# A change to a kernel

A Trainium2 kernel in Tile for eight cores. Each change is traced through the code before it is run; then its result is given, and at the end why.

## The inputs

From the reference program:

~~~python
kernel_name = 'mk_cond_seq_d1_seqx_r4_319652'
~~~

The reference program's inputs, by name, type and shape, before any split over the cores:

~~~text
x: bfloat16 [2, 1024, 256]
cond_1024: bfloat16 [2, 256]
L0_cond_ln1_w: bfloat16 [256]
L0_cond_ln1_b: bfloat16 [256]
L0_cond_ln2_w: bfloat16 [256]
L0_cond_ln2_b: bfloat16 [256]
L0_cond_wq: bfloat16 [256, 256]
L0_cond_bq: bfloat16 [256]
L0_cond_wk: bfloat16 [256, 256]
L0_cond_bk: bfloat16 [256]
L0_cond_wv: bfloat16 [256, 256]
L0_cond_bv: bfloat16 [256]
L0_cond_wo: bfloat16 [256, 256]
L0_cond_bo: bfloat16 [256]
L0_cond_wt_attn: bfloat16 [256, 512]
L0_cond_bt_attn: bfloat16 [512]
L0_cond_wt_ffn: bfloat16 [256, 512]
L0_cond_bt_ffn: bfloat16 [512]
L0_cond_w1: bfloat16 [256, 1024]
L0_cond_b1: bfloat16 [1024]
L0_cond_w2: bfloat16 [1024, 256]
L0_cond_b2: bfloat16 [256]
~~~

## The kernel

This version passes the check below. Lines that stand in the diff are not repeated here, as marked.

~~~python
from concourse import bass, mybir, masks
F32 = mybir.dt.float32
BF = mybir.dt.bfloat16
# ... lines 4 to 12 stand in the diff
        "cond_1024": ("core_a", None),
    }
def kernel(tc, ins, outs):
    nc = tc.nc
    L = {k[len("L0_cond_"):]: v for k, v in ins.items() if k.startswith("L0_cond_")}
    x, cond, out = ins["x"], ins["cond_1024"], outs[0]
    sp, act, pool, dve, pe = nc.sync, nc.scalar, nc.gpsimd, nc.vector, nc.tensor
# ... lines 20 to 27 stand in the diff
    ):
        def bank(p, name, dt=F32):
            n = (512 if dt == F32 else 1024) * (2 if p is psT else 1)
            t = p.tile([128, n], dt, name=name, tag="T" if p is psT else "S" if p is psS else "O")
            return t[:, 0:512]
        xt = cp.tile([128, 4, 2, 256], BF, name="xt")
        for i in range(2):
            sp.dma_start(
                out=xt[:, 2 * i:2 * i + 2],
                in_=x[0, i * 512:(i + 1) * 512, :].rearrange("(b p t) d -> p b t d", b=2, t=2),
            )
        def cols(eng, ap, n, name):
            t = cp.tile([128, n], BF, name=name)
            eng.dma_start(out=t[:], in_=ap.rearrange("(c p) -> p c", p=128))
            return t
        def wload(eng, ap, kt, f, name):
            t = cp.tile([128, kt, f], BF, name=name)
            eng.dma_start(out=t[:], in_=ap.rearrange("(c p) f -> p c f", p=128))
            return t
        def bcast(eng, ap, name):
            t = cp.tile([128, 256], BF, name=name)
            eng.dma_start(out=t[:], in_=ap.rearrange("(o f) -> o f", o=1).broadcast_to([128, 256]))
            return t
        wk = wload(sp, L["wk"], 2, 256, "wk")
        cT = cols(sp, cond[0, :], 2, "cT")
        wta = wload(sp, L["wt_attn"], 2, 512, "wta")
        wq = wload(sp, L["wq"], 2, 256, "wq")
        bta = cols(sp, L["bt_attn"], 4, "bta")
        l1w = cols(sp, L["ln1_w"], 2, "l1w")
        l1b = cols(sp, L["ln1_b"], 2, "l1b")
        bqp = cp.tile([128, 3, 2, 64], BF, name="bqp")
        dve.memset(bqp[:], 0.0)
        sp.dma_start(out=bqp[0:1, 0:2, :, 0:48], in_=L["bq"][0:192].rearrange("(o t r p) -> o t r p", o=1, t=2, r=2))
        sp.dma_start(out=bqp[0:1, 2, :, 0:32], in_=L["bq"][192:256].rearrange("(o r p) -> o r p", o=1, r=2))
        wv = wload(sp, L["wv"], 2, 256, "wv")
        pid = sp.partition_id()
        qb = pid % 4
        xr = cp.tile([128, 2, 256], BF, name="xr")
        sp.dma_start(out=xr[:], in_=x[0, bass.ds(qb * 256, 256), :].rearrange("(p t) d -> p t d", t=2))
        wo = wload(sp, L["wo"], 2, 256, "wo")
        bvc = cols(sp, L["bv"], 2, "bvc")
        bo = bcast(sp, L["bo"], "bo")
        b2 = bcast(sp, L["b2"], "b2")
        wtf = wload(sp, L["wt_ffn"], 2, 512, "wtf")
        btf = cols(sp, L["bt_ffn"], 4, "btf")
        l2w = cols(sp, L["ln2_w"], 2, "l2w")
        l2b = cols(sp, L["ln2_b"], 2, "l2b")
        w1 = wload(sp, L["w1"], 2, 1024, "w1")
        b1r = cp.tile([128, 1024], BF, name="b1r")
        onesq = cp.tile([128, 128], BF, name="onesq")
        w2 = wload(sp, L["w2"], 8, 256, "w2")
        b1c = cols(sp, L["b1"], 8, "b1c")
        mhalf = cp.tile([128, 4], F32, name="mhalf")
        dve.memset(mhalf[:], -0.5)
        junk = cp.tile([128, 4], F32, name="junk")
        act.activation(junk[:], mhalf[:], ACTF.Exp)
        mask1f = cp.tile([128, 3], F32, name="mask1f")
        dve.memset(mask1f[:], 1.0)
        onecol = cp.tile([128, 1], F32, name="onecol")
        dve.memset(onecol[:], 1.0)
        ident = cp.tile([128, 128], BF, name="ident")
        masks.make_identity(nc, ident[:])
        for r in range(2):
            m = mask1f[64 * r:64 * r + 64]
            pool.affine_select(out=m, in_=m, compare_op=ALU.is_ge, fill=0.0, base=0, pattern=[[-16, 3]],
                               channel_multiplier=1)
            pool.affine_select(out=m, in_=m, compare_op=ALU.is_ge, fill=0.0, base=15, pattern=[[16, 3]],
                               channel_multiplier=-1)
            o = onecol[64 * r:64 * r + 64]
            pool.affine_select(out=o, in_=o, compare_op=ALU.is_equal, fill=0.0, base=-48, pattern=[[0, 1]],
                               channel_multiplier=1)
        mask1 = cp.tile([128, 3], BF, name="mask1")
        pool.tensor_copy(mask1[:], mask1f[:])
        wkp = cp.tile([128, 2, 3, 2, 64], BF, name="wkp")
        dve.memset(wkp[:], 0.0)
        wqp = cp.tile([128, 2, 3, 2, 64], BF, name="wqp")
        dve.memset(wqp[:], 0.0)
        for wp_, w_ in ((wkp, wk), (wqp, wq)):
            for k in range(2):
                act.copy(wp_[:, k, 0:2, :, 0:48], w_[:, k, 0:192].rearrange("p (t r c) -> p t r c", t=2, r=2))
                act.copy(wp_[:, k, 2, :, 0:32], w_[:, k, 192:256].rearrange("p (r c) -> p r c", r=2))
        e0 = cp.tile([128, 256], BF, name="e0")
        pool.memset(e0[:], 0.0)
        pool.memset(e0[0:1, :], 1.0)
        pool.memset(b1r[:], 0.0)
        pool.memset(onesq[:], 1.0)
        xw = cp.tile([128, 512], BF, name="xw")
        dve.memset(xw[:], 0.0)
        V = cp.tile([128, 8, 16, 32], BF, name="V")
# ... lines 117 to 123 stand in the diff
            pe.matmul(ps[:, 0:4], lhsT=ident[:], rhs=bt[:], start=True, stop=False, skip_group_check=True)
            for c in range(4):
                for k in range(2):
                    pe.matmul(ps[:, c:c + 1], lhsT=wt[:, k, c * 128:(c + 1) * 128], rhs=cT[:, k:k + 1],
                              start=False, stop=(k == 1), skip_group_check=True)
            A = cp.tile([128, 2], F32, name="A" + name)
            C = cp.tile([128, 2], F32, name="C" + name)
            dve.scalar_tensor_tensor(C[:], in0=ps[:, 2:4], scalar=1.0, in1=lb[:], op0=ALU.add, op1=ALU.mult)
            dve.scalar_tensor_tensor(A[:], in0=ps[:, 2:4], scalar=1.0, in1=lw[:], op0=ALU.add, op1=ALU.mult)
            dve.tensor_tensor(C[:], ps[:, 0:2], C[:], op=ALU.add)
            return A, C
        st1 = cp.tile([128, 8, 6], F32, name="st1")
        mv1 = cp.tile([128, 8, 2], F32, name="mv1")
        ve1 = [cp.tile([128, 4], F32, name=f"ve1{b}") for b in range(3)]
        rs1 = [cp.tile([128, 4], F32, name=f"rs1{b}") for b in range(3)]
        nm1 = [cp.tile([128, 4], F32, name=f"nm1{b}") for b in range(3)]
        BATCH = [(0, 4), (4, 6), (6, 8)]
        def bn(j):
            dve.bn_stats(st1[:, j], xt[:, j // 2, j % 2])
        def aggr(b):
            j0, j1 = BATCH[b]
            for j in range(j0, j1):
                dve.bn_aggr(mv1[:, j], st1[:, j])
            n = j1 - j0
            dve.tensor_scalar(ve1[b][:, 0:n], mv1[:, j0:j1, 1], 1e-5, None, op0=ALU.add)
            pool.tensor_tensor(rs1[b][:, 0:n], ve1[b][:, 0:n], mhalf[:, 0:n], op=ALU.pow)
        def negm(b):
            j0, j1 = BATCH[b]
            dve.scalar_tensor_tensor(nm1[b][:, 0:j1 - j0], in0=mv1[:, j0:j1, 0], scalar=-1.0,
                                     in1=rs1[b][:, 0:j1 - j0], op0=ALU.mult, op1=ALU.mult)
        def zs(j, eng):
            b = 0 if j < 4 else j // 2 - 1
            i = j - BATCH[b][0]
            z, xj = zt[:, j // 2, j % 2], xt[:, j // 2, j % 2]
            if eng is dve:
                dve.tensor_scalar(z, xj, mv1[:, j, 0:1], rs1[b][:, i:i + 1], op0=ALU.subtract, op1=ALU.mult)
            else:
                act.activation(z, xj, ACTF.Identity, scale=rs1[b][:, i:i + 1], bias=nm1[b][:, i:i + 1])
        qoff = [None]
        xnT = cp.tile([128, 2, 1024], BF, name="xnT")
        zt = cp.tile([128, 4, 2, 256], BF, name="zt")
        def warm(n, p=None):
            ps = bank(p or psT, "ps_w")
            for _ in range(n):
                pe.matmul(ps[:], lhsT=ident[:], rhs=xw[:], start=True, stop=True)
        def xpose(i):
            pss = []
            for d in range(2):
                ps = bank(psT if i and d else psS, "ps_t", BF)
                for j in range(4):
                    pe.transpose(ps[:, j * 128:(j + 1) * 128], zt[:, 2 * i + j // 2, j % 2, d * 128:(d + 1) * 128],
                                 ident[:])
                pss.append(ps)
            return pss
        def xevac(i, ps, d, eng, c0=0, c1=512):
            o = xnT[:, d, i * 512 + c0:i * 512 + c1]
            if eng is dve:
                dve.tensor_scalar(o, ps[:, c0:c1], A1[:, d:d + 1], C1[:, d:d + 1], op0=ALU.mult, op1=ALU.add)
            else:
                act.activation(o, ps[:, c0:c1], ACTF.Identity, scale=A1[:, d:d + 1], bias=C1[:, d:d + 1])
        PAIRS = [(t, i) for t in range(3) for i in range(3 if t < 2 else 2)]
        def head_of(p, r):
# ... lines 186 to 192 stand in the diff
            o = KT[t][:, c * 512:(c + 1) * 512]
            if eng is act:
                act.activation(o, ps[:], ACTF.Identity, bias=onecol[:])
            else:
                dve.tensor_scalar(o, ps[:], onecol[:], None, op0=ALU.add)
        def emit_q(t, ps=None):
            ps = bank(psT, "ps_q") if ps is None else ps
            pe.matmul(ps[:, 0:256], lhsT=bqp[:, t].rearrange("p r c -> p (r c)"), rhs=e0[:], start=True, stop=False)
            for k in range(2):
                pe.matmul(ps[:, 0:256], lhsT=wqp[:, k, t].rearrange("p r c -> p (r c)"),
                          rhs=xnT[:, k, bass.ds(qoff[0], 256)], start=False, stop=(k == 1))
            return ps
        def evac_q(t, i, ps, eng):
            p = 3 * t + i
            if eng is dve:
# ... lines 208 to 284 stand in the diff
                          start=(first and kt == 0), stop=(last and kt == 3), skip_group_check=True)
        st_ = {}
        b1f = cp.tile([128, 8], F32, name="b1f")
        def prep_b1():
            pool.tensor_copy(b1f[:], b1c[:])
            sp.dma_start(out=b1r[0:1, :], in_=L["b1"].rearrange("(o f) -> o f", o=1))
        def prep_tail():
            bvb = cp.tile([128, 2, 128], BF, name="bvb")
            pool.tensor_copy(bvb[:], bvc[:].unsqueeze(2).broadcast_to([128, 2, 128]))
            yield
            st_["A2"], st_["C2"] = condition(wtf, btf, l2w, l2b, "f")
            ps = bank(psS, "ps_b")
            for k in range(2):
                pe.matmul(ps[:, 0:256], lhsT=bvb[:, k, :], rhs=wo[:, k, :], start=(k == 0), stop=(k == 1))
            bw = cp.tile([128, 256], F32, name="bw")
            act.copy(bw[:], ps[:, 0:256])
            yield
            pool.tensor_tensor(bw[:], bw[:], bo[:], op=ALU.add)
            xb = st_["xb"] = cp.tile([128, 2, 256], F32, name="xb")
            for qt in range(2):
                yield
                pool.tensor_tensor(xb[:, qt], xr[:, qt], bw[:], op=ALU.add)
            yield
            st_["xh"] = cp.tile([128, 256], BF, name="xbh")
            pool.tensor_copy(st_["xh"][:], xb[:, 1])
# ... lines 310 to 323 stand in the diff
            b = max(i for i, v in enumerate(HB[qt]) if v <= f0)
            g = HB[qt][b]
            return tl_[qt]["hp"][b][:, (f0 - g) * 128:(f1 - g) * 128]
        def ffn_bias(qt, b):
            if b == 0:
                tl_[qt]["hp"] = [bank(psS, "ps_h") for _ in HB[qt][1:]]
            for f in range(HB[qt][b], HB[qt][b + 1]):
                pe.matmul(hsl(qt, f, f + 1), lhsT=b1r[:, f * 128:(f + 1) * 128],
                          rhs=e0[:, 0:128], start=(f in HB[qt]), stop=False, skip_group_check=True)
        def ffn1(qt, f0, f1):
            D = tl_[qt]
            if f0 == 0:
                D["hT"] = wp.tile([128, 8, 128], BF, name="hT")
                D["hp"] = [bank(psS, "ps_h") for _ in range(2)]
            for f in range(f0, f1):
                c = slice(f * 128, (f + 1) * 128)
                for k in range(2):
                    pe.matmul(hsl(qt, f, f + 1), lhsT=w1[:, k, c],
                              rhs=D["xn2"][:, k, :], start=(f in HB[qt] and k == 0), stop=(f + 1 in HB[qt] and k == 1), skip_group_check=True)
        def gelu(qt, f0, f1):
            D = tl_[qt]
            act.activation(D["hT"][:, f0:f1, :], hsl(qt, f0, f1).rearrange("p (f t) -> p f t", t=128), ACTF.Gelu)
        def gelu1(qt, f):
            act.activation(tl_[qt]["hT"][:, f, :], hsl(qt, f, f + 1), ACTF.Gelu, bias=b1f[:, f:f + 1])
        def ffn2(qt, ps, start):
            D = tl_[qt]
            for f in range(8):
                pe.matmul(ps, lhsT=D["hT"][:, f, :], rhs=w2[:, f, :], start=(start and f == 0), stop=(f == 7),
                          skip_group_check=True)
        def send(qt):
            y = tl_[qt]["y"]
            every = cp.tile([128, 8, 256], BF, name=f"every{qt}")
            with tc.collective(replica_groups=[list(range(8))], shared_outs=[every[:]], sems=1) as cc:
                (recv,) = cc.sems
                inc = cc.remote_dma_broadcast_einops(every[:], y[:], remote_sem=recv, repeat="R p f -> S p R f")
                cc.wait_inc(recv, inc, acquire=[every[:]])
            tl_[qt]["every"] = every
        def store(qt, eng, r0, r1):
            eng.dma_start(out=out.rearrange("b (q p t) d -> t p (b q) d", q=4, t=2)[qt][:, r0:r1],
# ... lines 363 to 407 stand in the diff
                dve.tensor_scalar(xn2[:, d], ps, A2[:, d:d + 1], C2[:, d:d + 1], op0=ALU.mult, op1=ALU.add)
            else:
                act.activation(xn2[:, d], ps, ACTF.Identity, scale=A2[:, d:d + 1], bias=C2[:, d:d + 1])
        def run(g):
            for _ in g:
                pass
        order = {mybir.EngineType.PE, mybir.EngineType.Activation, mybir.EngineType.DVE, mybir.EngineType.Pool}
        with tc.manual_schedule(engines=order):
            warm(8)
            pidp = pe.partition_id()
            qoff[0] = (pidp % 4) * 256
            for j in range(4):
                bn(j)
            aggr(0)
            bn(4)
            bn(5)
            aggr(1)
            bn(6)
            negm(0)
            bn(7)
            aggr(2)
            zs(0, act)
            zs(1, act)
            zs(2, dve)
            negm(1)
            zs(3, act)
            zs(4, dve)
            zs(5, act)
            A1, C1 = condition(wta, bta, l1w, l1b, "a")
            warm(6)
            p0 = xpose(0)
            zs(6, dve)
            zs(7, dve)
            warm(1)
            p1 = xpose(1)
            xevac(0, p0[0], 0, dve)
            xevac(0, p0[1], 1, act)
            xevac(1, p1[0], 0, dve)
            xevac(1, p1[1], 1, act)
            emit_k(0, 0, dve)
            q0 = emit_q(0, bank(psO, "ps_q"))
            evac_q(0, 0, q0, act)
# ... lines 450 to 546 stand in the diff
        def wo_into(ps, last):
# ... lines 548 to 577 stand in the diff
            D["OT"] = wp.tile([128, 2, 128], BF, name="OT")
            dve.tensor_copy(D["OT"][:], ps[:, 0:256])
            for f in range(4):
                gelu1(0, f)
            for f in range(4, 8):
                gelu1(0, f)
            x1p = bank(psS, "ps_x1")
            x1_into(x1p[:, 0:256], [st_["xh"][:], st_["xl"][:]])
            wo_into(x1p[:, 0:256], True)
            y0p = bank(psT, "ps_y")[:, 0:256]
            x1_into(y0p, [tl_[0]["xh"][:], tl_[0]["xl"][:]])
            st = wp.tile([128, 6], F32, name="st2")
            mv = wp.tile([128, 2], F32, name="mv2")
            rs = wp.tile([128, 1], F32, name="rs2")
            ve = wp.tile([128, 1], F32, name="ve2")
            dve.bn_stats(st[:], x1p[:, 0:256])
            dve.bn_aggr(mv[:], st[:])
            dve.tensor_scalar(ve[:], mv[:, 1:2], 1e-5, None, op0=ALU.add)
            pool.tensor_tensor(rs[:], ve[:], mhalf[:, 0:1], op=ALU.pow)
            xc = wp.tile([128, 256], BF, name="xc")
            dve.tensor_scalar(xc[:], x1p[:, 0:256], mv[:, 0:1], None, op0=ALU.subtract)
            y1p = bank(psO, "ps_y1")[:, 0:256]
            ffn2(0, y0p, False)
            y0 = tl_[0]["y"] = cp.tile([128, 256], BF, name="y0")
            act.copy(y0[:], y0p)
            send(0)
            store(0, sp, 0, 4)
            x1_into(y1p, [st_["xh"][:], st_["xl"][:], b2[:]])
            wo_into(y1p, False)
            ffn_bias(1, 0)
            dr = wp.tile([128, 128], BF, name="dr")
            dve.tensor_scalar(dr[:], ident[:], rs[:], None, op0=ALU.mult)
            xn2 = D["xn2"] = wp.tile([128, 2, 128], BF, name="xn2")
            zb = bank(psT, "ps_zt")
            zp = [zb[:, 0:128], zb[:, 128:256]]
            for d in range(2):
                pe.matmul(zp[d][:, 0:128], lhsT=xc[:, d * 128:(d + 1) * 128], rhs=dr[:], start=True, stop=True)
            xn_evac(xn2, 0, zp[0][:, 0:128], dve)
            xn_evac(xn2, 1, zp[1][:, 0:128], act)
            ffn_bias(1, 1)
            ffn_bias(1, 2)
            D["hT"] = wp.tile([128, 8, 128], BF, name="hT")
            for fs, k in (((0, 1, 2), 0), ((0, 1), 1), ((3, 4), 0), ((2, 3, 4), 1), ((5, 6, 7), 0), ((5, 6, 7), 1)):
                for f in fs:
                    pe.matmul(hsl(1, f, f + 1), lhsT=w1[:, k, f * 128:(f + 1) * 128], rhs=xn2[:, k, :], start=False,
                              stop=(f + 1 in HB[1] and k == 1), skip_group_check=True)
                    if k == 1 and f + 1 in HB[1]:
                        gelu(1, HB[1][HB[1].index(f + 1) - 1], f + 1)
            ffn2(1, y1p, False)
            y1 = D["y"] = cp.tile([128, 256], BF, name="y1")
            act.copy(y1[:], y1p)
            store(0, act, 4, 8)
            send(1)
            store(1, sp, 0, 8)
~~~

## The check

Each version is built for the chip and then run in the instruction-level simulator with its race detector on. The run must end, and the outputs must be finite and agree with the reference within bounds. A version can fail by a data race, a semaphore race, a deadlock, NaN or inf, wrong values, a read of memory that it has not written, or a refusal by the build. The simulator fills memory that was never written with NaN and refuses most reads of bytes that still belong to an earlier tile. Tile gives a tile its slot at its first write; tiles of one tag take their slots in the order in which the code first writes them, while other ready work may be reordered; a deadlock over slots is found when the kernel is built. The race detector takes semaphore waits and drains, with what follows from them, as order. Queue order serves between TensorE's matmuls and transposes, except in the row-tile case below; on another engine it does not order a compute instruction's write after an earlier compute instruction's read, whatever the distance. It also counts as data races, when nothing orders them, two engines on one PSUM bank and 32-partition quadrant, reads included; two matmuls from different row tiles of one tiling mode into one bank and quadrant; and two Pool instructions in which different Q7 cores both read or both write the same 16 partitions, the cores being counted from each operand's start partition. A wait on an engine's compute instruction covers its earlier compute instructions. Most reads of SBUF or PSUM bytes last written under another tensor's name are refused, padding included.

## Change 1, to the kernel above

~~~diff
--- before.py
+++ after.py
@@ -4,9 +4,9 @@
 ALU = mybir.AluOpType
 ACTF = mybir.ActivationFunctionType
 AX = mybir.AxisListType
-NG = 6
-ASSIST = {(P, 0) for P in (4, 6, 7, 8, 9, 10, 12, 13)}
-DIAG = (15,)
+DIAG = (0, 1, 2, 3)
+FULL = (14, 15)
+SHIFT, LIM = 64.0, 1e32
 def input_shard_spec():
     return {
         "x": ("core_a", None, None),
@@ -20,8 +20,7 @@
     with (
         tc.sbuf_pool(name="const", bufs=1) as cp,
         tc.sbuf_pool(name="work", bufs=2) as wp,
-        tc.sbuf_pool(name="pt", bufs=12) as ptp,
-        tc.sbuf_pool(name="rt", bufs=3) as rtp,
+        tc.sbuf_pool(name="pt", bufs=20) as ptp,
         tc.psum_pool(name="psS", bufs=3) as psS,
         tc.psum_pool(name="psT", bufs=2) as psT,
         tc.psum_pool(name="psO", bufs=1) as psO,
@@ -117,7 +116,11 @@
         dve.memset(V[:, :, :, 16:32], 0.0)
         dve.memset(V[:, :, :, 16:17], 1.0)
         KT = [cp.tile([128, 1024], BF, name=f"KT{t}") for t in range(3)]
-        QMn = {P: cp.tile([128, 128], BF, name=f"QMn{P}") for P, r in sorted(ASSIST)}
+        nshift = cp.tile([128, 1], F32, name="nshift")
+        dve.memset(nshift[:], -SHIFT)
+        flag = cp.tile([1, 1], mybir.dt.int32, name="flag")
+        lmax = cp.tile([128, 2], F32, name="lmax")
+        over = cp.tile([128, 2], BF, name="over")
         QM = [cp.tile([128, 256], BF, name=f"QM{p}") for p in range(8)]
         def condition(wt, bt, lw, lb, name):
             ps = bank(psT if name == "a" else psS, "ps_c" + name)
@@ -186,7 +189,7 @@
             t, i = PAIRS[p]
             return 6 * t + (3 if t < 2 else 2) * r + i
         def emit_k(t, c, eng):
-            ps = bank(psS if t == 2 else psT, "ps_k")
+            ps = bank(psT if t == 0 else psO, "ps_k")
             for k in range(2):
                 pe.matmul(ps[:], lhsT=wkp[:, k, t].rearrange("p r c -> p (r c)"),
                           rhs=xnT[:, k, c * 512:(c + 1) * 512], start=(k == 0), stop=(k == 1))
@@ -208,77 +211,46 @@
                 dve.tensor_scalar(QM[p][:], ps[:, 0:256], mask1f[:, i:i + 1], None, op0=ALU.mult)
             else:
                 act.activation(QM[p][:], ps[:, 0:256], ACTF.Copy, scale=mask1f[:, i:i + 1])
-            for P, r in ASSIST:
-                if P % 8 == p:
-                    pool.tensor_scalar(QMn[P][64 * r:64 * r + 64, :], QM[p][64 * r:64 * r + 64, (P // 8) * 128:(P // 8 + 1) * 128],
-                                       -1.0, None, op0=ALU.mult)
-        def emit_v(k2, ps=None):
-            ps = bank(psT, "ps_v") if ps is None else ps
+        def emit_v(k2):
+            ps = bank(psO, "ps_v")
             for kk in range(2):
                 for k in range(2):
                     kt = 2 * k2 + kk
                     pe.matmul(ps[:, kk * 256:(kk + 1) * 256], lhsT=xnT[:, k, kt * 128:(kt + 1) * 128], rhs=wv[:, k, :],
                               start=(k == 0), stop=(k == 1))
-            act.copy(V[:, 2 * k2:2 * k2 + 2, :, 0:16], ps[:].rearrange("p (t h d) -> p t h d", t=2, d=16))
+            dve.tensor_copy(V[:, 2 * k2:2 * k2 + 2, :, 0:16], ps[:].rearrange("p (t h d) -> p t h d", t=2, d=16))
         Mn = cp.tile([128, 16, 2, 3], BF, name="Mn")
-        DG, RT = {}, {}
-        dump = cp.tile([128, 512], BF, name="dump")
-        SQ = [(1, 0), (0, 0), (1, 1), (0, 1)]
-        SL = [(1, 0), (1, 1), (0, 0), (0, 1)]
-        TQ = [(1, 0), (0, 0), (1, 1), (0, 1)]
-        def sq(q):
-            return SL[q % 4] if q >= 56 else SQ[q % 4]
-        def s_mm(q):
-            P, (r, c) = q // 4, sq(q)
+        DG = {}
+        def s_mm(P, r, c):
             qt, p = divmod(P, 8)
             rows = slice(64 * r, 64 * r + 64)
             ps = bank(psS, "ps_s")
-            two = (P, r) in ASSIST and c == 0
-            lhsT = QM[p][rows, qt * 128:(qt + 1) * 128]
-            pe.matmul(ps[:], lhsT=lhsT, rhs=KT[PAIRS[p][0]][rows, c * 512:(c + 1) * 512], start=True, stop=not two)
-            if two:
-                pe.matmul(ps[:], lhsT=QMn[P][rows, :], rhs=KT[PAIRS[p][0]][rows, 512:1024], start=False, stop=True)
-            return ps
-        def s_red(q, ps):
-            P, (r, c) = q // 4, sq(q)
-            qt, p = divmod(P, 8)
-            if (P, r) in ASSIST:
-                if c == 0:
-                    RT[P, r] = rtp.tile([128, 512], F32, name="RT")
-                    act.activation(RT[P, r][:], ps[:], ACTF.Relu)
-                    return
-                dve.tensor_tensor_reduce(out=dump[:], in0=ps[:], in1=RT.pop((P, r))[:], scale=-1.0, scalar=3.0e38,
-                                         op0=ALU.add, op1=ALU.min, accum_out=Mn[:, P, r, 2:3])
+            pe.matmul(ps[:], lhsT=QM[p][rows, qt * 128:(qt + 1) * 128],
+                      rhs=KT[PAIRS[p][0]][rows, c * 512:(c + 1) * 512], start=True, stop=True)
+            dve.tensor_reduce(Mn[:, P, r, c:c + 1], ps[:], axis=AX.X, op=ALU.max, negate=True)
+        def s_max(P, r, full, diag):
+            m = Mn[:, P, r, 0:1]
+            if full:
+                m = Mn[:, P, r, 2:3]
+                dve.tensor_scalar(m, Mn[:, P, r, 0:1], Mn[:, P, r, 1:2], None, op0=ALU.min)
+            if diag:
+                DG[P, r] = wp.tile([128, 128], BF, name="dg", tag=f"dg{r}")
+                dve.tensor_scalar(DG[P, r][:], ident[:], m, None, op0=ALU.mult)
             else:
-                dve.tensor_reduce(Mn[:, P, r, c:c + 1], ps[:], axis=AX.X, op=ALU.max, negate=True)
-                if c == 0:
-                    return
-                e = dve if P == 15 else pool
-                e.tensor_scalar(Mn[:, P, r, 2:3], Mn[:, P, r, 0:1], Mn[:, P, r, 1:2], None, op0=ALU.min)
-            if P in DIAG:
-                dg = DG[P, r] = wp.tile([128, 128], BF, name="dg", tag=f"dg{r}")
-                if P == 15:
-                    dve.tensor_scalar(dg[:], ident[:], Mn[:, P, r, 2:3], None, op0=ALU.mult)
-                else:
-                    pool.tensor_tensor(dg[:], ident[:], Mn[:, P, r, 2:3].broadcast_to([128, 128]), op=ALU.mult)
-            else:
-                sp.dma_start(out=QM[p][64 * r + 48:64 * r + 49, qt * 128:(qt + 1) * 128], in_=Mn[:, P, r, 2:3])
-        def t_mm(q, ps, ks):
-            P, (r, c) = q // 4, TQ[q % 4]
+                qt, p = divmod(P, 8)
+                sp.dma_start(out=QM[p][64 * r + 48:64 * r + 49, qt * 128:(qt + 1) * 128], in_=m)
+        def t_mm(P, r, c, ps, kt, diag):
             qt, p = divmod(P, 8)
             rows = slice(64 * r, 64 * r + 64)
-            for kt in ks:
-                pe.matmul(ps[:, kt * 128:(kt + 1) * 128],
-                          lhsT=KT[PAIRS[p][0]][rows, c * 512 + kt * 128:c * 512 + (kt + 1) * 128],
-                          rhs=QM[p][rows, qt * 128:(qt + 1) * 128], start=(P not in DIAG or kt == 0), stop=(P not in DIAG),
-                          skip_group_check=(P in DIAG))
-        def t_diag(q, ps):
-            P, (r, c) = q // 4, TQ[q % 4]
-            pe.matmul(ps[:].rearrange("p (k q) -> p k q", k=4), lhsT=onesq[:],
+            pe.matmul(ps[:, kt * 128:(kt + 1) * 128],
+                      lhsT=KT[PAIRS[p][0]][rows, c * 512 + kt * 128:c * 512 + (kt + 1) * 128],
+                      rhs=QM[p][rows, qt * 128:(qt + 1) * 128], start=(not diag or kt == 0), stop=not diag,
+                      skip_group_check=diag)
+        def t_diag(P, r, ps):
+            pe.matmul(ps.rearrange("p (k q) -> p k q", k=4), lhsT=onesq[:],
                       rhs=DG[P, r][:].unsqueeze(1).broadcast_to([128, 4, 128]), start=False, stop=True,
                       skip_group_check=True)
-        def t_pv(q, PT, O, first=False, last=False):
-            P, (r, c) = q // 4, TQ[q % 4]
+        def t_pv(P, r, c, PT, O, first=False, last=False):
             h = head_of(P % 8, r)
             for kt in range(4):
                 pe.matmul(O[:, h, :], lhsT=PT[:, kt * 128:(kt + 1) * 128], rhs=V[:, 4 * c + kt, h, :],
@@ -310,14 +282,12 @@
             yield
             st_["xl"] = cp.tile([128, 256], BF, name="xbl")
             pool.tensor_tensor(st_["xl"][:], xb[:, 1], st_["xh"][:], op=ALU.subtract)
-        def norm(O, h0, h1, On, e):
+        def norm(O, h0, h1, On):
             n = h1 - h0
             rec = wp.tile([128, n, 1], F32, name="rec", tag=f"rec{n}")
             dve.reciprocal(rec[:], O[:, h0:h1, 16:17])
-            if e is pool:
-                yield -1
-            e.tensor_tensor(On[:, h0 * 16:h1 * 16].rearrange("p (h d) -> p h d", d=16), O[:, h0:h1, 0:16],
-                            rec[:].broadcast_to([128, n, 16]), op=ALU.mult)
+            dve.tensor_tensor(On[:, h0 * 16:h1 * 16].rearrange("p (h d) -> p h d", d=16), O[:, h0:h1, 0:16],
+                              rec[:].broadcast_to([128, n, 16]), op=ALU.mult)
         tl_ = {0: {}, 1: {}}
         HB = {0: (0, 4, 8), 1: (0, 2, 5, 8)}
         def hsl(qt, f0, f1):
@@ -363,45 +333,43 @@
                           in_=tl_[qt]["every"][:, r0:r1])
         def emit_tail(qt, On):
             D = tl_[qt]
+            def T(name, shape, dt):
+                if name not in D:
+                    D[name] = cp.tile(shape, dt, name=f"{name}_{qt}")
+                return D[name]
             ps = bank(psS, "ps_ot", BF)
             for d in range(2):
                 pe.transpose(ps[:, d * 128:(d + 1) * 128], On[:, d * 128:(d + 1) * 128], ident[:])
-            OT = wp.tile([128, 2, 128], BF, name="OT")
+            OT = T("OT", [128, 2, 128], BF)
             dve.tensor_copy(OT[:], ps[:, 0:256])
             yield 2
             ps = bank(psS, "ps_wo")
             for k in range(2):
                 pe.matmul(ps[:, 0:256], lhsT=OT[:, k, :], rhs=wo[:, k, :], start=(k == 0), stop=(k == 1))
-            x1 = wp.tile([128, 256], F32, name="x1")
+            x1 = T("x1", [128, 256], F32)
             dve.tensor_tensor(x1[:], ps[:, 0:256], st_["xb"][:, qt], op=ALU.add)
             yield 1
-            st = wp.tile([128, 6], F32, name="st2")
-            mv = wp.tile([128, 2], F32, name="mv2")
-            ve = wp.tile([128, 1], F32, name="ve2")
-            rs = wp.tile([128, 1], F32, name="rs2")
+            st, mv = T("st2", [128, 6], F32), T("mv2", [128, 2], F32)
+            ve, rs = T("ve2", [128, 1], F32), T("rs2", [128, 1], F32)
             dve.bn_stats(st[:], x1[:])
-            yield 1
             dve.bn_aggr(mv[:], st[:])
             dve.tensor_scalar(ve[:], mv[:, 1:2], 1e-5, None, op0=ALU.add)
-            yield -1
             pool.tensor_tensor(rs[:], ve[:], mhalf[:, 0:1], op=ALU.pow)
-            z2 = wp.tile([128, 256], BF, name="z2")
-            x1b = D["x1b"] = wp.tile([128, 256], F32, name="x1b")
+            z2 = T("z2", [128, 256], BF)
+            x1b = T("x1b", [128, 256], F32)
+            xh, xl = T("xh", [128, 256], BF), T("xl", [128, 256], BF)
             pool.tensor_tensor(x1b[:], x1[:], b2[:], op=ALU.add)
-            yield -1
-            D["xh"] = wp.tile([128, 256], BF, name="x1h")
-            D["xl"] = wp.tile([128, 256], BF, name="x1l")
-            pool.tensor_copy(D["xh"][:], x1b[:])
-            pool.tensor_tensor(D["xl"][:], x1b[:], D["xh"][:], op=ALU.subtract)
-            yield 1000
+            pool.tensor_copy(xh[:], x1b[:])
+            pool.tensor_tensor(xl[:], x1b[:], xh[:], op=ALU.subtract)
+            yield 2
             dve.tensor_scalar(z2[:], x1[:], mv[:, 0:1], rs[:], op0=ALU.subtract, op1=ALU.mult)
             yield 1
-            D["xn2"] = wp.tile([128, 2, 128], BF, name="xn2")
+            xn2 = T("xn2", [128, 2, 128], BF)
             ps = bank(psS, "ps_zt", BF)
             for d in range(2):
                 pe.transpose(ps[:, d * 128:(d + 1) * 128], z2[:, d * 128:(d + 1) * 128], ident[:])
             for d in range(2):
-                xn_evac(D["xn2"], d, ps[:, d * 128:(d + 1) * 128], dve)
+                xn_evac(xn2, d, ps[:, d * 128:(d + 1) * 128], dve)
         def xn_evac(xn2, d, ps, eng):
             A2, C2 = st_["A2"], st_["C2"]
             if eng is dve:
@@ -450,97 +418,126 @@
             emit_k(0, 1, act)
             evac_q(0, 1, q0, act)
             evac_q(0, 2, q0, act)
-            O, PTs, Ons, pend = {}, {}, {}, []
-            done = {0: 0, 1: 0}
-            S = lambda q: s_red(q, s_mm(q))
-            def expo2(ts, tp):
+            emit_k(1, 0, act)
+            units = [(P, r) for P in range(16) for r in (1, 0)]
+            S = [(P, r, c) for P, r in units for c in range(2 if P in FULL else 1)]
+            O, PTs = {}, []
+            Ons = [cp.tile([128, 256], BF, name=f"On{qt}") for qt in range(2)]
+            def score(i):
+                if i < len(S):
+                    P, r, c = S[i]
+                    s_mm(P, r, c)
+                    if c or P not in FULL:
+                        s_max(P, r, P in FULL, P in DIAG)
+            def tpart(d, tp):
+                P, c = divmod(d, 2)
+                for kt in range(4):
+                    for i, r in enumerate((1, 0)):
+                        t_mm(P, r, c, tp[:, i * 512:(i + 1) * 512], kt, P in DIAG)
+                if P in DIAG:
+                    for i, r in enumerate((1, 0)):
+                        t_diag(P, r, tp[:, i * 512:(i + 1) * 512])
+            def expo(tp, bias):
                 PT = ptp.tile([128, 1024], BF, name="PT")
-                act.activation(PT[:], tp[:], ACTF.Exp, scale=0.25)
-                for i, t in enumerate(ts):
-                    PTs[t] = PT[:, i * 512:(i + 1) * 512]
-                    pend.append(t)
+                act.activation(PT[:], tp[:], ACTF.Exp, scale=0.25, bias=bias)
+                return PT
             def pv(v):
-                qt = v // 32
-                if done[qt] == 0:
+                qt = v // 16
+                if v % 16 == 0:
                     O[qt] = psO.tile([128, 16, 32], F32, name="O", tag="O")
-                    Ons[qt] = wp.tile([128, 256], BF, name="On")
-                done[qt] += 1
-                t_pv(v, PTs.pop(v), O[qt], done[qt] == 1, done[qt] == 32)
-            def tmain2(ts):
-                tp = psT.tile([128, 1024], F32, name="ps_st", tag="T")
-                for kt in range(4):
-                    for i, t in enumerate(ts):
-                        t_mm(t, tp[:, i * 512:(i + 1) * 512], [kt])
-                return tp
-            def q_tile(t, ps=None):
-                ps = emit_q(t, ps)
+                P, c = divmod(v, 2)
+                for i, r in enumerate((1, 0)):
+                    t_pv(P, r, c, PTs[v][:, i * 512:(i + 1) * 512], O[qt], v % 16 == 0 and i == 0,
+                         v % 16 == 15 and i == 1)
+            def q_tile(t):
+                ps = emit_q(t, bank(psO, "ps_q"))
                 for i in range(3 if t < 2 else 2):
-                    evac_q(t, i, ps, act)
-            S(0)
-            S(1)
-            emit_v(0)
-            S(2)
-            S(3)
-            emit_v(1)
-            S(4)
-            S(5)
-            emit_k(1, 0, act)
-            S(6)
-            S(7)
-            emit_k(1, 1, act)
-            S(8)
-            q_tile(1, bank(psO, "ps_q"))
+                    evac_q(t, i, ps, dve)
+            fill = {
+                0: lambda: q_tile(1),
+                2: lambda: emit_k(1, 1, dve),
+                4: lambda: emit_k(2, 0, dve),
+                5: lambda: q_tile(2),
+                7: lambda: emit_v(0),
+                9: lambda: emit_v(1),
+                11: lambda: emit_v(2),
+                12: lambda: emit_k(2, 1, dve),
+                14: lambda: emit_v(3),
+            }
             prep_b1()
-            fill = {
-                9: lambda: emit_v(2, bank(psO, "ps_v")),
-                10: lambda: emit_v(3, bank(psO, "ps_v")),
-                14: lambda: emit_k(2, 0, dve),
-                16: lambda: emit_k(2, 1, dve),
-                19: lambda: q_tile(2, bank(psO, "ps_q")),
-            }
-            LAG, NQ = 9, 64
             prep = prep_tail()
             tail0 = None
-            nxt = hold = 0
+            nxt = hold = done = 0
+            Os = cp.tile([128, 16, 17], F32, name="Os")
+            def l_max(qt, l):
+                dve.tensor_reduce(lmax[:, qt:qt + 1], l, axis=AX.XY, op=ALU.max)
+                dve.tensor_scalar(over[:, qt:qt + 1], lmax[:, qt:qt + 1], LIM, None, op0=ALU.is_ge)
             def tail_0():
-                Os = wp.tile([128, 16, 17], F32, name="Os")
                 act.copy(Os[:], O[0][:, :, 0:17])
                 yield 1
-                yield from norm(Os, 0, 16, Ons[0], pool)
-                yield 3
+                l_max(0, Os[:, :, 16:17])
+                norm(Os, 0, 16, Ons[0])
+                yield 1
                 yield from emit_tail(0, Ons[0])
-            for s in range(9, NQ + 1):
-                t = s - LAG
-                if t % 2 == 0:
-                    tt = psT.tile([128, 1024], F32, name="ps_st", tag="T")
-                tp = tt[:, t % 2 * 512:t % 2 * 512 + 512]
-                t_mm(t, tp, [0])
-                c0 = s < NQ and (s // 4, sq(s)[0]) in ASSIST and sq(s)[1] == 0
-                if s < NQ:
-                    sps = s_mm(s)
-                t_mm(t, tp, [1, 2, 3])
-                if c0:
-                    s_red(s, sps)
-                if t % 2:
-                    expo2((t - 1, t), tt)
-                if s < NQ and not c0:
-                    s_red(s, sps)
-                for _ in range(2):
-                    if s >= 21 and len(pend) >= 4 and pend[3] <= t - 2 and not (pend[0] >= 32 and s < hold):
-                        for v in pend[:4]:
-                            pv(v)
-                        del pend[:4]
-                        if done[0] == 32 and tail0 is None:
-                            tail0, nxt, hold = tail_0(), s, s + 3
-                if s in fill:
-                    fill[s]()
-                if s >= 19 and s % 4 == 3:
+            LEAD = 6
+            for i in range(4):
+                score(i)
+            for d in range(32):
+                tp = psT.tile([128, 1024], F32, name="ps_st", tag="T")
+                tpart(d, tp)
+                if d < 2:
+                    score(4 + d)
+                PTs.append(expo(tp, nshift[:]))
+                if d in fill:
+                    fill[d]()
+                score(LEAD + d)
+                n = 0
+                while d >= 16 and done + 1 < d and n < 4 and not (done >= 16 and d < hold):
+                    pv(done)
+                    done += 1
+                    n += 1
+                    if done == 16:
+                        tail0, nxt, hold = tail_0(), d, d + 2
+                if d >= 5 and d % 2:
                     next(prep, None)
-                if tail0 is not None and s >= nxt:
-                    n = next(tail0, 1000)
-                    nxt = s + n if n > 0 else s + 1 + (2 - s) % 4
-            while nxt < 1000:
-                nxt = s + next(tail0)
+                if tail0 is not None and d >= nxt:
+                    nxt = d + next(tail0, 1000)
+            for i in range(LEAD + 32, len(S)):
+                score(i)
+            while done < 28:
+                pv(done)
+                done += 1
+            l_max(1, O[1][:, 0:12, 16:17])
+            fp = bank(psS, "ps_flag")
+            pe.matmul(fp[0:1, 0:2], lhsT=onesq[:, 0:1], rhs=over[:], start=True, stop=True)
+            dve.tensor_reduce(flag[:], fp[0:1, 0:2], axis=AX.X, op=ALU.max)
+            redo = nc.values_load(flag[0:1, 0:1], min_val=0, max_val=128)
+            for v in range(28, 32):
+                pv(v)
+            norm(O[1], 0, 16, Ons[1])
+            for _ in tail0:
+                pass
+        with tc.If(redo > 0):
+            for qt in range(2):
+                Or = psO.tile([128, 16, 32], F32, name="O", tag="O")
+                for p in range(8):
+                    P = 8 * qt + p
+                    for r in (1, 0):
+                        for c in range(2):
+                            s_mm(P, r, c)
+                        s_max(P, r, True, True)
+                        tp = psT.tile([128, 1024], F32, name="ps_st", tag="T")
+                        for c in range(2):
+                            for kt in range(4):
+                                t_mm(P, r, c, tp[:, c * 512:(c + 1) * 512], kt, True)
+                            t_diag(P, r, tp[:, c * 512:(c + 1) * 512])
+                        PT = expo(tp, 0.0)
+                        for c in range(2):
+                            t_pv(P, r, c, PT[:, c * 512:(c + 1) * 512], Or, p == 0 and r == 1 and c == 0,
+                                 p == 7 and r == 0 and c == 1)
+                norm(Or, 0, 16, Ons[qt])
+                if qt == 0:
+                    run(emit_tail(0, Ons[0]))
         def x1_into(ps, parts):
             for i, p in enumerate(parts):
                 pe.matmul(ps, lhsT=ident[:], rhs=p, start=(i == 0), stop=False, skip_group_check=True)
@@ -548,30 +545,9 @@
             for k in range(2):
                 pe.matmul(ps, lhsT=tl_[1]["OT"][:, k, :], rhs=wo[:, k, :], start=False, stop=(last and k == 1),
                           skip_group_check=True)
-        def diag2(ts, tp):
-            for i, t in enumerate(ts):
-                t_diag(t, tp[:, i * 512:(i + 1) * 512])
-            expo2(ts, tp)
         with tc.manual_schedule(engines=order - {mybir.EngineType.Pool}):
-            expo2((56, 58), tmain2((56, 58)))
-            t15 = tmain2((60, 62))
-            for v in pend[:-2]:
-                pv(v)
-            next(tail0)
-            diag2((60, 62), t15)
-            expo2((57, 59), tmain2((57, 59)))
-            t15 = tmain2((61, 63))
-            run(norm(O[1], 0, 12, Ons[1], dve))
-            diag2((61, 63), t15)
-            run(tail0)
-            for v in (56, 58, 60, 62, 57, 59, 61, 63):
-                pv(v)
             ffn1(0, 0, 8)
             On, D = Ons[1], tl_[1]
-            rec = wp.tile([128, 4, 1], F32, name="rec", tag="rec4")
-            dve.reciprocal(rec[:], O[1][:, 12:16, 16:17])
-            dve.tensor_tensor(On[:, 192:256].rearrange("p (h d) -> p h d", d=16), O[1][:, 12:16, 0:16],
-                              rec[:].broadcast_to([128, 4, 16]), op=ALU.mult)
             ps = bank(psT, "ps_ot", BF)
             for d in range(2):
                 pe.transpose(ps[:, d * 128:(d + 1) * 128], On[:, d * 128:(d + 1) * 128], ident[:])
~~~

### Trace

1. The diff, hunk by hunk.
 - Constants: `ASSIST` and `NG` go; `DIAG = (0, 1, 2, 3)`, `FULL = (14, 15)`, `SHIFT`, `LIM` come in.
 - Pools: `pt` goes from 12 to 20 buffers, `rt` goes away. `work` stays at `bufs=2`.
 - New const tiles: `nshift`, `flag`, `lmax`, `over`; `QMn` goes.
 - `emit_k` uses psT for t = 0 and psO otherwise; `emit_v` uses psO and evacuates on VectorE.
 - `s_mm`/`s_red` become `s_mm` plus `s_max`; in the main loop the `dg0` and `dg1` tags now serve P = 0 to 3. `t_mm` and `t_pv` take P, r, c; `t_diag` takes P and r.
 - `norm` is always on VectorE; `emit_tail` keeps its tiles in `cp`.
 - The main loop is rewritten: `units`, `S`, `score`, `tpart`, `expo`, `fill`, the flag, and a `tc.If` that redoes the work.
 - The last block loses its early matmuls and the second normalisation.

2. PSUM space. psS has 3 banks, psT 2 tiles of 2 banks, psO 1 bank: 3 + 4 + 1 = 8, as before. `O` is 16·32·4 = 2048 bytes, one bank. `pt` grows by 8·2048 = 16 KiB per partition while `rt` frees 3·2048 = 6 KiB. The full SBUF sum cannot be formed simply, since the unchanged tiles lie mostly in `cp`; nothing in the visible sizes approaches the limit.

3. Indices of `S`. For P below 14 there is one entry per (P, r), r = 1 first. So score(0) and score(1) are P = 0, score(2) and score(3) P = 1, score(4) is (2, 1), score(5) is (2, 0), score(6) is (3, 1), score(7) is (3, 0), score(8) is (4, 1). With P = 14, 15 taking c = 0 and 1, the list has 28 + 8 = 36 entries. The loop issues 4, then 4 and 5 at d = 0 and 1, then 6 + d up to 37; `score` guards `i < len(S)`. All entries are issued once.

4. `PTs` slots. The first `pv` comes at d = 16, when PT 0 to 16 have been made: 17 tiles of 20. Four are used per trip after that: done is 4, 8, 12, 16 after d = 16, 17, 18, 19. The hold until d = 21 adds PT 20 only, so few are live. This closes: 20 buffers suffice.

5. psO order. `q0`, `emit_k(1, 0)`, the fills at d = 0 to 14, then `O[0]` at d = 16. The last fill is `emit_v(3)` at d = 14. `O[1]` waits for `act.copy(Os[:], O[0][:, :, 0:17])`, which `tail_0` issues at d = 19 before any `pv(16)`. This closes.

6. `dg` slots. `DG[P, r] = wp.tile([128, 128], BF, name="dg", tag=f"dg{r}")` lives in `work`, two slots per tag. Tag `dg1` is written first for P = 0, then 1, 2, 3. Question: when DG[2, 1] is written, is DG[0, 1] done with? Its readers are `t_diag(0, 1, ...)`. `tpart(d, tp)` uses `P, c = divmod(d, 2)`, so P = 0 is read at d = 0 and again at d = 1. The slot comes free only after `tpart(1)`.

7. When is DG[2, 1] written? The loop at d = 0 runs `tpart(0)`, then `if d < 2: score(4 + d)`, which is score(4) = (2, 1). Since 2 is in `DIAG`, `s_max` issues `dve.tensor_scalar(DG[P, r][:], ident[:], m, ...)`. So VectorE at d = 0 meets a write that waits for TensorE's `t_diag` of d = 1. This alone is only a stall, if TensorE can reach d = 1.

8. What TensorE has before `tpart(1)`. After score(4), d = 0 issues `expo` (ScalarE), then `fill[0]` = `q_tile(1)`, then `score(LEAD + d)` = score(6).
 - `emit_q(1, bank(psO, "ps_q"))`: the psO slot was last held by `emit_k(1, 0, act)`, evacuated on ScalarE. No VectorE wait here.
 - score(6) is (3, 1): `s_mm` reads `QM[p][rows, ...]` with p = 3.

9. Who writes QM[3]? `evac_q(t, i, ...)` has `p = 3 * t + i`, so t = 1, i = 0. The changed `q_tile` calls `evac_q(t, i, ps, dve)`: `dve.tensor_scalar(QM[p][:], ps[:, 0:256], mask1f...)`. In VectorE's code order this follows the DG[2, 1] write of score(4). The passing version evacuated these on `act`, so this coupling is new.

10. The cycle, with all edges:
 - VectorE's DG[2, 1] write waits for the release of DG[0, 1], hence for TensorE's `t_diag(0, 1)` of d = 1.
 - That matmul stands behind TensorE's `s_mm(3, 1, 0)` of score(6) at d = 0.
 - That matmul waits for QM[3], written by VectorE's `evac_q(1, 0)`.
 - That write stands behind VectorE's DG[2, 1] write.
 Could an engine go around? The whole loop is inside `with tc.manual_schedule(engines=order)`, whose set names PE and DVE, so both keep the written order. The Trainium skill's PSUM page says that VectorE's queue is strict FIFO, and that TensorE's matmuls start and complete in program order. No edge can be skipped.

11. Check of the other side: is any earlier write of QM[3] sufficient? Before the loop only `evac_q(0, ...)` runs, giving QM 0 to 2. Could the slot come from elsewhere? `dg1` has only two buffers, both holding P = 0 and P = 1, each still to be read. So no escape.

12. DG[3, 1] in score(6) has the same shape: it needs DG[1, 1], read last at d = 3. Before `tpart(3)` TensorE issues score(5), score(7), score(8), which need three psS banks. The reduce of score(6) precedes the DG[3, 1] write, so three banks can be had. That one would only stall; the cycle of step 10 is met first anyway.

13. The remaining places, briefly. `over` has both columns written by `l_max` before the flag matmul: column 0 in `tail_0`, column 1 after `done` reaches 28, covering heads 0 to 11, which are P = 8 to 13. P = 14, 15 use the true maximum over both chunks. The smallest sum for a row is about exp(−64) ≈ 1.6e−28, whose reciprocal is finite in fp32. The `Os` tile in `cp` is read after ScalarE's copy. `flag` is written by VectorE from PSUM, as fp32 counts into int32. How `values_load` and `tc.If` build is not shown by the printed lines. The value and range questions among these are not met before the cycle.

14. Weighing. The slot cycle is certain on the written order, over two slots of `dg1`, and stands at the first trip of the loop. Value and range questions come after it. The forecast is a deadlock, most likely found when the kernel is built; the remaining doubt is whether the manual schedule holds VectorE strictly to code order.

Verdict before the run: it deadlocks (chance of passing: 10 in 100).

### Result

The version deadlocked.

~~~text
concourse.bass_interp.DeadlockException: Deadlock detected!
Tile dg_388 (needed by I-389, InstTensorScalarPtr from kernel.py::238) is waiting for a slot of tag 'dg1' of pool 'work' (bufs=2); all of that tag's slots are held by dg_357, dg_367.
If the tiles on a line above must be live at the same time, raise bufs= for their tag or give some of them another tag.
Core 0, ins I-396, InstTensorScalarPtr from kernel.py::211 deadlocked waiting for instruction I-389, InstTensorScalarPtr from kernel.py::238 to start in instruction I-396
Core 0, ins I-397, InstTensorScalarPtr from kernel.py::211 deadlocked waiting for instruction I-396, InstTensorScalarPtr from kernel.py::211 to start in instruction I-397
Core 0, ins I-398, InstTensorScalarPtr from kernel.py::211 deadlocked waiting for instruction I-397, InstTensorScalarPtr from kernel.py::211 to start in instruction I-398
Core 0, ins I-400, InstMatmult from kernel.py::228 deadlocked waiting for instruction I-396, InstTensorScalarPtr from kernel.py::211 to complete in instruction I-400
Core 0, ins I-401, InstTensorReduce from kernel.py::230 deadlocked waiting for instruction I-400, InstMatmult from kernel.py::228 to complete in instruction I-401
Core 0, ins I-401, InstTensorReduce from kernel.py::230 deadlocked waiting for instruction I-398, InstTensorScalarPtr from kernel.py::211 to start in instruction I-401
Core 0, ins I-403, InstTensorScalarPtr from kernel.py::238 deadlocked waiting for instruction I-401, InstTensorReduce from kernel.py::230 to complete in instruction I-403
Core 0, ins I-403, InstTensorScalarPtr from kernel.py::238 deadlocked waiting for instruction I-389, InstTensorScalarPtr from kernel.py::238 to start in instruction I-403
Core 0, ins I-405, InstMatmult from kernel.py::245 deadlocked waiting for instruction I-400, InstMatmult from kernel.py::228 to start in instruction I-405
Core 0, ins I-406, InstMatmult from kernels/kernel.
~~~

## Trying a fix

Steps 6 to 11 found this cycle: dg_388 is DG[2, 1], refused while dg_357 and dg_367 hold tag `dg1`; I-389 blocks evacuations I-396 to I-398, hence I-400, the score matmul. Four diagonals per r must live, so each parity of P gets its own two-slot tag.

~~~diff
--- before.py
+++ after.py
@@ -235,5 +235,5 @@
                 dve.tensor_scalar(m, Mn[:, P, r, 0:1], Mn[:, P, r, 1:2], None, op0=ALU.min)
             if diag:
-                DG[P, r] = wp.tile([128, 128], BF, name="dg", tag=f"dg{r}")
+                DG[P, r] = wp.tile([128, 128], BF, name="dg", tag=f"dg{r}{P % 2}")
                 dve.tensor_scalar(DG[P, r][:], ident[:], m, None, op0=ALU.mult)
             else:
~~~

P = 0 and 2 share one two-slot tag per r, P = 1 and 3 another, so no main-loop diagonal waits for a reader. The redo reuses the tags after those reads. The cost is four 256-byte slots, 1 KiB per partition. The loop leaves `done` at 30, so `pv(28)` and `pv(29)` run twice, but numerator and sum double alike. The unrun `values_load` and `tc.If` are the main remaining risk. Chance of passing: 73 in 100.

The patched version passed the check.

The run confirms that parity tags end the deadlock and that the values agree; a chip did not run it. The patch cures the fault, adds no wait and gives up 1 KiB per partition. "Four diagonals per r must live" is too strong: with three 'dg1' slots the write of DG[3, 1] would only stall until `tpart(1)`. `range(28, 32)` could become `range(done, 32)`, ending the repeated `pv`. Nothing printed shows whether the redo arm executed.

## Why change 1 failed

The deciding rule, which the check states, is that a tile gets its slot at its first write, in code order within its tag; the message adds that it waits while all slots are held. `manual_schedule` names both engines, so neither can go around. Before the change `DIAG = (15,)` wrote one diagonal per tag against two slots, and `q_tile` evacuated QM[3] on ScalarE, away from VectorE's queue.

On a chip. The build stops while the instructions are being ordered, so no program exists and nothing reaches a chip.

The trace in hindsight. The forecast was right, and step 10 decided it. Step 4 is false in "Four are used per trip after that": that holds for d = 16 to 19 and 21; none are used at 20 and one per trip from 22, which leaves `done` at 30 after d = 31. Its conclusion on the 20 buffers stands. The result settles step 14's doubt whether VectorE keeps code order. Step 12's stall at DG[3, 1] was not run with two slots in all; in the patched version P = 1 and 3 have two slots of their own, so it does not arise there.

To carry over. When a change makes more tiles share a tag, or moves their producers ahead of the readers, under a manual schedule, find the last reader of the tile whose slot is needed. Then check that nothing queued before that reader waits for work queued behind the new write.
